# Layer-normed attention plus top-two routed mixture-of-experts, added to the input

A Trainium2 kernel in raw Bass, and a series of changes to it. Each change is traced through the code, then its result is given.

The kernel normalises 2048 tokens, transposes them, and splits each operand of the projections, the router and the gate and up products into a high and a low float32r part, so that three matmuls approximate one fp32 product. It then works through four blocks of 512 tokens: block 0 and block 3 are traced with Python integers and the two between run in a `Fori` loop on every engine. Each block does attention and the shared expert, while blocks 1 to 3 also work through 40 tiles of routed rows, which gpsimd scatters into `xs`, sync loads and stores back to `ys`, and gpsimd finally gathers. Tensor fills the eight PSUM banks `sc`, `gu_p`, `acc` and `misc`, and scalar and vector evacuate them. Explicit semaphores with running totals order every hand-over between engines and DMAs.

## The inputs

The reference program's inputs, by name, type and shape:

~~~text
L0_attn_x: float32 [8, 256, 128]
L0_attn_W_Q: float32 [128, 128]
L0_attn_W_K: float32 [128, 128]
L0_attn_W_V: float32 [128, 128]
L0_attn_W_O: float32 [128, 128]
L0_ffn_shared_gate: float32 [256, 128]
L0_ffn_shared_up: float32 [256, 128]
L0_ffn_shared_down: float32 [128, 256]
L0_ffn_gate_w: float32 [8, 128, 256]
L0_ffn_up_w: float32 [8, 128, 256]
L0_ffn_down_w: float32 [8, 256, 128]
L0_ffn_router_w: float32 [8, 128]
L0_ffn_routing_bias: float32 [8]
~~~

## The kernel

This version passes the check below.

~~~python
import concourse.bass as bass
from concourse import mybir
from contextlib import ExitStack
def attention_moe_kernel(nc, x, w_proj, w_gu, w_dn, r_bias, rope, pick, shapes, out, xs, ys):
    fp32 = mybir.dt.float32
    fr = mybir.dt.float32r
    i32 = mybir.dt.int32
    ALU = mybir.AluOpType
    ACT = mybir.ActivationFunctionType
    AX = mybir.AxisListType
    TOK, D = x.shape
    NE = 8
    NX = NE + 1
    BLK = 512
    NB = TOK // BLK
    T = TOK // 128
    TB = BLK // 128
    SEQ = 256
    HEADS, HD = 16, 8
    SCALE = HD ** -0.5
    EPS = 1e-5
    PV, PO, PR = 512, 640, 768
    WP = w_proj.shape[1]
    TERMS = 3 * HD
    TERMS_MAX = TERMS + 2
    NT = 40
    BATCHES = [0, 4, 4, 2]
    assert sum(BATCHES) * 4 == NT and NT * 128 == xs.shape[0]
    PER = BATCHES[1]
    with ExitStack() as ctx:
        def sb(name, shape, dt=fp32):
            return ctx.enter_context(nc.sbuf_tensor(name, shape, dt))
        def sem(name):
            return ctx.enter_context(nc.semaphore(name))
        xr = sb("xr", [128, T, 128])
        xh = sb("xh", [128, TOK], fr)
        xl = sb("xl", [128, TOK], fr)
        wp_h = sb("wp_h", [128, WP], fr)
        wp_l = sb("wp_l", [128, WP], fr)
        gu_h = sb("gu_h", [128, NX * 512], fr)
        gu_l = sb("gu_l", [128, NX * 512], fr)
        dn = sb("dn", [128, NX * 2 * 128])
        sel = sb("sel", [128, 16, 128], fr)
        rope_t = sb("rope_t", [128, 2, BLK])
        cst = sb("cst", [128, 256 + 1 + 16 + NT])
        v_all = sb("v_all", [128, T, 128])
        v_aug = sb("v_aug", [128, TB, HEADS, 32])
        qst = sb("qst", [128, 4, BLK], fr)
        kst = sb("kst", [128, 4, BLK], fr)
        mx = sb("mx", [128, 128])
        one = sb("one", [128, 128])
        nmh = sb("nmh", [64, 128], fr)
        nml = sb("nml", [64, 128], fr)
        pt = sb("pt", [128, 2, 4, 2, 512])
        sg = sb("sg", [128, 2, 512])
        hid = sb("hid", [128, 2, 512])
        t1 = sb("t1", [128, BLK])
        t2 = sb("t2", [128, BLK])
        vh = sb("vh", [128, 2, BLK], fr)
        vl = sb("vl", [128, 2, BLK], fr)
        cx = sb("cx", [128, 4, BLK])
        cn = sb("cn", [128, TB, 128])
        ch = sb("ch", [128, BLK], fr)
        cl = sb("cl", [128, BLK], fr)
        rc = sb("rc", [128, TB, 16])
        tile_buf = sb("tile_buf", [128, 2048])
        xth = sb("xth", [128, 2, 512], fr)
        xtl = sb("xtl", [128, 2, 512], fr)
        htb = sb("htb", [128, 2, 256])
        sm = sb("sm", [128, 4, T])
        w_tok = sb("w_tok", [128, 2, T])
        pos = sb("pos", [128, 2, T], i32)
        tile_e = sb("tile_e", [1, NT], i32)
        flat = pt.rearrange("p a b c d -> p (a b c d)")
        gu_raw = flat[:, 0:NX * 512]
        sel_raw = flat[:, NX * 512:NX * 512 + 2048].rearrange("p (a n) -> p a n", a=16)
        wp_raw = flat[:, NX * 512 + 2048:NX * 512 + 2048 + WP]
        cmp_ = hid.rearrange("p a n -> p (a n)").rearrange("p (f t e) -> p f t e", f=NE, t=T)
        cmp_n = hid.rearrange("p a n -> p (a n)")[:, 0:NE * 16].rearrange("p (e j) -> p e j", e=NE)
        cmp_t = hid.rearrange("p a n -> p (a n)")[:, 128:128 + NT * NE].rearrange("p (i e) -> p i e", e=NE)
        xn = tile_buf[:, :].rearrange("p (t d) -> p t d", t=T)
        xs_t = tile_buf[:, 0:1024].rearrange("p (a j d) -> p a j d", a=2, j=4)
        sg_t = tile_buf[:, 1024:1536].rearrange("p (a n) -> p a n", a=2)
        h_t = tile_buf[:, 1536:2048].rearrange("p (a n) -> p a n", a=2)
        y_got = gu_l.bitcast(fp32)[:, 512:NX * 512].rearrange("p (s t d) -> p s t d", s=2, t=T)
        spare = cx.rearrange("p a n -> p (a n)")
        yb = spare[:, 0:1024].rearrange("p (a n) -> p a n", a=2)
        rt = spare[:, 1024:1536].rearrange("p (a n) -> p a n", a=4)
        small = spare[:, 1536:1664].rearrange("p (a n) -> p a n", a=8)
        st = spare[:, 1664:1760].rearrange("p (t k) -> p t k", t=T)
        mv = spare[:, 1760:1792].rearrange("p (t k) -> p t k", t=T)
        rbias = spare[:, 1792:1800]
        rot = [(t1[:, :], t2[:, :]), (sg[:, 0, :], sg[:, 1, :])]
        fin = cn.rearrange("p t n -> p (t n)")
        ident, tri, kone = cst[:, 0:128], cst[:, 128:256], cst[:, 256:257]
        steps, ramp = cst[:, 257:273], cst[0:1, 273:273 + NT]
        sc = ctx.enter_context(nc.psum_tensor("sc", [128, 4, 512], fp32))
        gu_p = ctx.enter_context(nc.psum_tensor("gu_p", [128, 2, 512], fp32))
        acc = ctx.enter_context(nc.psum_tensor("acc", [128, 512], fp32))
        misc = ctx.enter_context(nc.psum_tensor("misc", [128, 512], fp32))
        def sems(names):
            return [sem(n) for n in names.split()]
        ld_x = [sem(f"ld_x{j}") for j in range(4)]
        ld_gu = [sem(f"ld_gu{j}") for j in range(3)]
        ld_xs = [sem(f"ld_xs{j}") for j in range(2)]
        ld_wp, ld_c, ld_rope, ld_sel, ld_dn, ld_rb = sems("ld_wp ld_c ld_rope ld_sel ld_dn ld_rb")
        dve_chain, mx0_ok, one_ok, zero_ok, xs0 = sems("dve_chain mx0_ok one_ok zero_ok xs0")
        var_ok, sd_ok, xn_ok, xt_ok, xh_ok, xl_ok = sems("var_ok sd_ok xn_ok xt_ok xh_ok xl_ok")
        wph_ok, wpl_ok, guh_ok, gul_ok, sel_ok, vone_ok = sems("wph_ok wpl_ok guh_ok gul_ok sel_ok vone_ok")
        rt_ok, lg_ok, en_ok, mask_ok, cnt_ok, pos_ok, te_ok, sent = sems("rt_ok lg_ok en_ok mask_ok cnt_ok pos_ok te_ok sent")
        v_ok, vall_ok = sems("v_ok vall_ok")
        proj_ok, rope_ok, qk_ok, vh_ok, vl_ok = sems("proj_ok rope_ok qk_ok vh_ok vl_ok")
        pick_ok, qst_ok, kst_ok, vaug_ok = sems("pick_ok qst_ok kst_ok vaug_ok")
        a_ok, mx_ok, mt_ok, nmh_ok, nml_ok, mrow_ok = sems("a_ok mx_ok mt_ok nmh_ok nml_ok mrow_ok")
        b_ok, ex_ok, pv_ok, cx_ok, ct_ok, rc_ok, cn_ok = sems("b_ok ex_ok pv_ok cx_ok ct_ok rc_ok cn_ok")
        cnt2_ok, ch_ok, cl_ok, f_ok, ft_ok, o_ok, st_out = sems("cnt2_ok ch_ok cl_ok f_ok ft_ok o_ok st_out")
        g_ok, u_ok, silu_ok, h_ok, down_ok = sems("g_ok u_ok silu_ok h_ok down_ok")
        tx_ok, txh_ok, txl_ok, tg_ok, ts_ok, th_ok = sems("tx_ok txh_ok txl_ok tg_ok ts_ok th_ok")
        tht_ok, tt_ok, tdn_ok, ty_ok = sems("tht_ok tt_ok tdn_ok ty_ok")
        y_st = [sem(f"y_st{j}") for j in range(2)]
        got = [sem(f"got{n}") for n in range(NB)]
        sum_ok = sem("sum_ok")
        x_v = x.rearrange("(t p) d -> p t d", p=128)
        out_v = out.rearrange("(t p) d -> p t d", p=128)
        xs_v = xs.rearrange("(i p) d -> p i d", p=128)
        ys_v = ys.rearrange("(i p) d -> p i d", p=128)
        def tok(n):
            return bass.ds(n * BLK, BLK)
        def after(eng, sem_, count):
            if not isinstance(count, int) or count > 0:
                eng.wait_ge(sem_, count)
        def bank_of(w, hb):
            return (4 * w + hb) % 4
        def tiles(n):
            return 4 * BATCHES[n] if isinstance(n, int) else 4 * PER
        def batch0(n):
            return sum(BATCHES[:n]) if isinstance(n, int) else (n - 1) * PER
        def rows_bank(b):
            return gu_p[:, 1, :] if b == 0 else acc[:, :]
        def stored(eng, it, b):
            eng.wait_ge(y_st[b % 2], (batch0(it) // 2 + b // 2 + 1) * 16 if isinstance(it, int) else (it - 1) * 8 * PER + (b // 2 + 1) * 16)
        block = ctx.enter_context(nc.Block())
        @block.sync
        def _(sp):
            for j in range(4):
                sp.dma_start(xr[:, 4 * j:4 * j + 4, :], x_v[:, 4 * j:4 * j + 4, :]).then_inc(ld_x[j], 16)
                if j == 0:
                    sp.dma_start(cst[:, :], shapes).then_inc(ld_c, 16)
            sp.dma_start(rbias[:, :], r_bias.rearrange("(a e) -> a e", a=1).to_broadcast([128, NE])).then_inc(ld_rb, 16)
            sp.dma_start(rope_t[:, :, :], rope).then_inc(ld_rope, 16)
            sp.wait_ge(zero_ok, 1)
            sp.dma_start(xs_v, mx[:, :].rearrange("p (a d) -> p a d", a=1).to_broadcast([128, NT, 128])).then_inc(xs0, 16)
            sp.dma_start(dn[:, :], w_dn).then_inc(ld_dn, 16)
            def load_rows(q, b):
                sp.dma_start(xs_t[:, b % 2, :, :], xs_v[:, bass.ds(q * 4, 4), :]).then_inc(ld_xs[b % 2], 16)
            def store_rows(q, b):
                sp.wait_ge(ty_ok, q + 1)
                sp.dma_start(ys_v[:, bass.ds(q * 4, 4), :], yb[:, b % 2, :].rearrange("p (j d) -> p j d", j=4)).then_inc(y_st[b % 2], 16)
            def body(it, last):
                for b in range(2, tiles(it) // 4):
                    sp.wait_ge(tx_ok, batch0(it) + b - 1)
                    load_rows(batch0(it) + b, b)
                for b in range(tiles(it) // 4):
                    store_rows(batch0(it) + b, b)
                sp.wait_ge(nml_ok, it + 1)
                sp.wait_ge(nmh_ok, it + 1)
                sp.dma_start(qst.bitcast(fp32)[TERMS:TERMS + 97:32, :, :], nmh.bitcast(fp32)[:, :]).then_inc(mrow_ok, 16)
                sp.dma_start(qst.bitcast(fp32)[TERMS + 1:TERMS + 98:32, :, :], nml.bitcast(fp32)[:, :]).then_inc(mrow_ok, 16)
                if not last:
                    if isinstance(it, int):
                        sp.wait_ge(sent, 16 * 2 * T)
                    for b in range(2):
                        load_rows(batch0(it + 1) + b, b)
            body(0, False)
            with sp.Fori(1, NB - 1) as it:
                body(it, False)
            body(NB - 1, True)
            for n in range(NB):
                sp.wait_ge(sum_ok, n + 1)
                sp.dma_start(out_v[:, n * TB:n * TB + TB, :], xr[:, n * TB:n * TB + TB, :]).then_inc(st_out, 16)
            sp.wait_ge(st_out, 16 * NB)
        @block.gpsimd
        def _(pool):
            def rope_sum(n, w):
                pool.wait_ge(rope_ok, n * 2 + w + 1)
                pool.tensor_tensor(rot[w][0], *rot[w], ALU.add).then_inc(qk_ok, 1)
            def low_part(n, w):
                pool.wait_ge(vh_ok, n * 2 + w + 1)
                pool.tensor_tensor(vl[:, w, :], rot[w][0], vh.bitcast(fp32)[:, w, :], ALU.subtract).then_inc(vl_ok, 1)
            def values(n):
                after(pool, pv_ok, n * 4)
                pool.tensor_copy(v_aug[:, :, :, 0:HD], v_all[:, bass.ds(n * TB, TB), :].rearrange("p t (h d) -> p t h d", d=HD)).then_inc(vaug_ok, 1)
            pool.memset(mx[:, :], 0.0).then_inc(zero_ok, 1)
            pool.memset(one[:, :], 1.0).then_inc(one_ok, 1)
            pool.memset(v_aug[:, :, :, :], 1.0).then_inc(vone_ok, 1)
            pool.wait_ge(wph_ok, 1)
            pool.tensor_tensor(wp_l[:, :], wp_raw, wp_h.bitcast(fp32)[:, :], ALU.subtract).then_inc(wpl_ok, 1)
            for e in range(NX):
                pool.wait_ge(guh_ok, e + 1)
                cols = slice(512 * e, 512 * e + 512)
                pool.tensor_tensor(gu_l[:, cols], gu_raw[:, cols], gu_h.bitcast(fp32)[:, cols], ALU.subtract).then_inc(gul_ok, 1)
                if e in (4, 6):
                    rope_sum(0, e // 2 - 2)
                    low_part(0, e // 2 - 2)
            pool.wait_ge(vone_ok, 1)
            pool.wait_ge(vall_ok, 4)
            values(0)
            pool.wait_ge(xs0, 16)
            pool.wait_ge(pos_ok, 1)
            def send(t):
                for s in range(2):
                    pool.indirect_dma_start(out=xs, out_offset=bass.IndirectOffsetOnAxis(ap=pos[:, s, t:t + 1], axis=0),
                                            in_=xn[:, t, :], in_offset=None).then_inc(sent, 16)
            def body(it, last):
                if not last:
                    rope_sum(it + 1, 0)
                    low_part(it + 1, 0)
                    rope_sum(it + 1, 1)
                    low_part(it + 1, 1)
                    values(it + 1)
            for t in range(13):
                send(t)
            body(0, False)
            for t in range(13, T):
                send(t)
            with pool.Fori(1, NB - 1) as it:
                body(it, False)
            stored(pool, NB - 1, 0)
            stored(pool, NB - 1, 1)
            for t in range(T):
                for s in range(2):
                    pool.indirect_dma_start(out=y_got[:, s, t, :], out_offset=None, in_=ys,
                                            in_offset=bass.IndirectOffsetOnAxis(ap=pos[:, s, t:t + 1], axis=0)).then_inc(got[t // TB], 16)
        @block.scalar
        def _(act):
            act.dma_start(wp_raw, w_proj).then_inc(ld_wp, 16)
            act.dma_start(sel_raw, pick).then_inc(ld_sel, 16)
            for j in range(3):
                cols = slice(1536 * j, 1536 * j + 1536)
                act.dma_start(gu_raw[:, cols], w_gu[:, cols]).then_inc(ld_gu[j], 16)
            act.wait_ge(ld_wp, 16)
            act.activation(wp_h[:, :], wp_raw, ACT.Copy).then_inc(wph_ok, 1)
            act.wait_ge(ld_sel, 16)
            act.activation(sel[:, :, :], sel_raw, ACT.Copy).then_inc(sel_ok, 1)
            act.wait_ge(var_ok, 1)
            act.activation(sm[:, 1, :], sm[:, 0, :], ACT.Sqrt).then_inc(sd_ok, 1)
            def gate_up_high(e):
                act.wait_ge(ld_gu[e // 3], 16)
                cols = slice(512 * e, 512 * e + 512)
                act.activation(gu_h[:, cols], gu_raw[:, cols], ACT.Copy).then_inc(guh_ok, 1)
            for e in range(3):
                gate_up_high(e)
            for j in range(4):
                act.wait_ge(xt_ok, j + 1)
                act.activation(xh[:, tok(j)], sc[:, j, :], ACT.Copy).then_inc(xh_ok, 1)
            for e in range(3, 5):
                gate_up_high(e)
            def high_part(n, w):
                act.wait_ge(qk_ok, n * 2 + w + 1)
                act.activation(vh[:, w, :], rot[w][0], ACT.Copy).then_inc(vh_ok, 1)
            def k_rows(n, hb):
                act.wait_ge(pick_ok, n * 8 + 4 + hb + 1)
                act.activation(kst[:, hb, :], sc[:, bank_of(1, hb), :], ACT.Identity, bias=kone).then_inc(kst_ok, 1)
            high_part(0, 0)
            act.wait_ge(lg_ok, 1)
            act.activation(rt[:, 1, :], rt[:, 0, :], ACT.Exp, scale=-1.0).then_inc(en_ok, 1)
            gate_up_high(5)
            gate_up_high(6)
            high_part(0, 1)
            for j in range(4):
                act.wait_ge(v_ok, j + 1)
                act.activation(v_all[:, 4 * j:4 * j + 4, :], sc[:, j, :], ACT.Copy).then_inc(vall_ok, 1)
            for hb in range(4):
                k_rows(0, hb)
            gate_up_high(7)
            gate_up_high(8)
            act.wait_ge(gul_ok, NX)
            def tile_high(it, b):
                q = batch0(it) + b
                act.wait_ge(tx_ok, q + 1)
                if b >= 2:
                    act.wait_ge(tg_ok, (q - 1) * 4)
                act.activation(xth[:, b % 2, :], rows_bank(b), ACT.Copy).then_inc(txh_ok, 1)
            def tile_silu(it, s):
                i = batch0(it) * 4 + s
                act.wait_ge(tg_ok, i + 1)
                if s >= 2:
                    act.wait_ge(th_ok, i - 1)
                act.activation(sg_t[:, s % 2, :], gu_p[:, s % 2, 0:256], ACT.Silu).then_inc(ts_ok, 1)
            def tile_hidden_t(it, s):
                i = batch0(it) * 4 + s
                act.wait_ge(tht_ok, i + 1)
                if s >= 2:
                    act.wait_ge(tdn_ok, i - 1)
                act.activation(htb[:, s % 2, :], acc[:, 0:256], ACT.Copy).then_inc(tt_ok, 1)
            def tile_out(it, b):
                q = batch0(it) + b
                act.wait_ge(tdn_ok, q * 4 + 4)
                if b >= 2:
                    stored(act, it, b - 2)
                else:
                    act.wait_ge(ct_ok, it * 4)
                act.activation(yb[:, b % 2, :], misc[:, :], ACT.Copy).then_inc(ty_ok, 1)
            def silu(it, u):
                act.wait_ge(g_ok, it * 2 + u + 1)
                act.wait_ge(vl_ok, it * 2 + 2)
                act.activation(sg[:, u, :], acc[:, :], ACT.Silu).then_inc(silu_ok, 1)
            def body(it, last):
                n = tiles(it)
                for s in range(n + 2 if n else 0):
                    if s < n:
                        tile_silu(it, s)
                    if 1 <= s <= n:
                        tile_hidden_t(it, s - 1)
                    if s % 4 == 1 and s >= 5:
                        tile_out(it, (s - 5) // 4)
                    if s % 4 == 2 and s // 4 + 1 < n // 4:
                        tile_high(it, s // 4 + 1)
                act.wait_ge(mt_ok, it + 1)
                after(act, mrow_ok, it * 32)
                act.activation(nmh[:, :], sc[0:64, 0, 0:128], ACT.Copy, scale=-1.0).then_inc(nmh_ok, 1)
                silu(it, 0)
                silu(it, 1)
                for p in range(16):
                    hb, g = p // 4, p % 4
                    act.wait_ge(b_ok, it * 16 + p + 1)
                    after(act, pv_ok, it * 4 + max(hb - 1, 0))
                    act.activation(pt[:, hb % 2, g, :, :], sc[:, 2 * (p % 2):2 * (p % 2) + 2, :], ACT.Exp, scale=SCALE).then_inc(ex_ok, 1)
                if not last:
                    tile_high(it + 1, 0)
                act.wait_ge(cnt2_ok, it + 1)
                act.activation(ch[:, :], misc[:, :], ACT.Copy).then_inc(ch_ok, 1)
                if not last:
                    for hb in range(4):
                        k_rows(it + 1, hb)
                act.wait_ge(down_ok, it + 1)
                act.activation(fin, acc[:, :], ACT.Copy).then_inc(f_ok, 1)
            body(0, False)
            with act.Fori(1, NB - 1) as it:
                body(it, False)
            body(NB - 1, True)
        @block.vector
        def _(dve):
            chain = [0]
            def link(ins):
                chain[0] += 1
                ins.then_inc(dve_chain, 1)
                dve.wait_ge(dve_chain, chain[0])
            for t in range(T):
                dve.wait_ge(ld_x[t // 4], 16)
                last_st = dve.bn_stats(st[:, t, :], xr[:, t, :])
            link(last_st)
            for t in range(T):
                last_mv = dve.bn_aggr(mv[:, t, :], st[:, t, :])
            link(last_mv)
            dve.tensor_scalar(sm[:, 0, :], mv[:, :, 1], EPS, None, ALU.add).then_inc(var_ok, 1)
            dve.wait_ge(sd_ok, 1)
            link(dve.reciprocal(sm[:, 2, :], sm[:, 1, :]))
            link(dve.tensor_tensor(sm[:, 1, :], sm[:, 2, :], sm[:, 2, :], ALU.mult))
            link(dve.tensor_tensor(sm[:, 3, :], sm[:, 1, :], sm[:, 0, :], ALU.mult))
            link(dve.tensor_scalar(sm[:, 1, :], sm[:, 3, :], -0.5, 1.5, ALU.mult, ALU.add))
            link(dve.tensor_tensor(sm[:, 3, :], sm[:, 1, :], sm[:, 2, :], ALU.mult))
            for t in range(T):
                dve.tensor_scalar(xn[:, t, :], xr[:, t, :], mv[:, t, 0:1], sm[:, 3, t:t + 1], ALU.subtract, ALU.mult).then_inc(xn_ok, 1)
            for j in range(4):
                dve.wait_ge(xh_ok, j + 1)
                dve.tensor_tensor(xl[:, tok(j)], sc[:, j, :], xh.bitcast(fp32)[:, tok(j)], ALU.subtract).then_inc(xl_ok, 1)
            def rotate(n, w):
                dve.wait_ge(proj_ok, n * 2 + w + 1)
                if w == 0:
                    after(dve, vl_ok, n * 2)
                elif not (isinstance(n, int) and n == 0):
                    dve.wait_ge(h_ok, n * 2)
                dve.tensor_tensor(rot[w][0], gu_p[:, 0, :], rope_t[:, 0, :], ALU.mult)
                dve.tensor_tensor(rot[w][1], gu_p[:, 1, :], rope_t[:, 1, :], ALU.mult).then_inc(rope_ok, 1)
            def high_part(n, w):
                dve.wait_ge(qk_ok, n * 2 + w + 1)
                dve.wait_ge(pick_ok, n * 8)
                dve.tensor_copy(vh[:, w, :], rot[w][0]).then_inc(vh_ok, 1)
            def q_rows(n, hb):
                dve.wait_ge(pick_ok, n * 8 + hb + 1)
                dve.tensor_copy(qst[:, hb, :], sc[:, bank_of(0, hb), :]).then_inc(qst_ok, 1)
            te = lambda a: a.rearrange("p (t e) -> p t e", t=T)
            et = lambda a: a.rearrange("p (e t) -> p e t", e=NE)
            per_t = lambda a: a.rearrange("p e t -> p t e")
            dve.wait_ge(ld_rope, 16)
            rotate(0, 0)
            dve.wait_ge(rt_ok, 1)
            dve.wait_ge(ld_rb, 16)
            bias_b = rbias[:, :].rearrange("p (a e) -> p a e", a=1).to_broadcast([128, T, NE])
            dve.tensor_tensor(te(rt[:, 0, :]), te(misc[:, 0:128]), bias_b, ALU.add).then_inc(lg_ok, 1)
            rotate(0, 1)
            dve.wait_ge(en_ok, 1)
            link(dve.tensor_scalar(rt[:, 2, :], rt[:, 1, :], 1.0, None, ALU.add))
            link(dve.reciprocal(rt[:, 3, :], rt[:, 2, :]))
            prob = te(rt[:, 3, :])
            for f in range(NE):
                own = prob[:, :, f:f + 1]
                if f > 0:
                    last_c = dve.tensor_tensor(cmp_[:, f, :, 0:f], own.to_broadcast([128, T, f]), prob[:, :, 0:f], ALU.is_gt)
                last_c = dve.tensor_tensor(cmp_[:, f, :, f:NE], own.to_broadcast([128, T, NE - f]), prob[:, :, f:NE], ALU.is_ge)
            link(last_c)
            link(dve.tensor_reduce(te(rt[:, 0, :]), cmp_.rearrange("p f t e -> p t e f"), AX.X, ALU.add))
            dve.tensor_scalar(per_t(et(rt[:, 1, :])), te(rt[:, 0, :]), 2.5, None, ALU.is_lt).then_inc(mask_ok, 1)
            for hb in range(4):
                q_rows(0, hb)
            dve.wait_ge(mask_ok, 1)
            link(dve.tensor_tensor(per_t(et(rt[:, 2, :])), per_t(et(rt[:, 1, :])), prob, ALU.mult))
            link(dve.tensor_reduce(small[:, 0, :], per_t(et(rt[:, 2, :])), AX.X, ALU.add))
            link(dve.reciprocal(small[:, 1, :], small[:, 0, :]))
            share = small[:, 1, :].rearrange("p (a t) -> p a t", a=1).to_broadcast([128, NE, T])
            link(dve.tensor_tensor(et(rt[:, 2, :]), et(rt[:, 2, :]), share, ALU.mult))
            dve.wait_ge(cnt_ok, 1)
            counts, upto, place = rt[:, 3, :], rt[:, 0, :], hid.rearrange("p a n -> p (a n)")
            link(dve.tensor_copy(counts, misc[:, 128:256]))
            link(dve.tensor_tensor_scan(upto, one[:, :], counts, 0.0, ALU.mult, ALU.add))
            n_e, nt_e, end_e, base_e = (small[:, 2 + k, 0:NE] for k in range(4))
            link(dve.tensor_reduce(n_e, et(counts), AX.X, ALU.add))
            over = n_e.rearrange("p (e a) -> p e a", a=1).to_broadcast([128, NE, 16])
            limit = steps.rearrange("p (a j) -> p a j", a=1).to_broadcast([128, NE, 16])
            link(dve.tensor_tensor(cmp_n, over, limit, ALU.is_gt))
            link(dve.tensor_reduce(nt_e, cmp_n, AX.X, ALU.add))
            link(dve.tensor_tensor_scan(end_e, one[:, 0:NE], nt_e, 0.0, ALU.mult, ALU.add))
            ends = end_e[0:1].rearrange("p (a e) -> p a e", a=1).to_broadcast([1, NT, NE])
            link(dve.tensor_tensor(cmp_t[0:1], ends, ramp.rearrange("p (i a) -> p i a", a=1).to_broadcast([1, NT, NE]), ALU.is_le))
            link(dve.tensor_reduce(place[0:1, 512:512 + NT], cmp_t[0:1], AX.X, ALU.add))
            dve.tensor_scalar(tile_e[:, :], place[0:1, 512:512 + NT], float(NE - 1), 1.0, ALU.min, ALU.add).then_inc(te_ok, 1)
            link(dve.tensor_tensor(base_e, end_e, nt_e, ALU.subtract))
            link(dve.scalar_tensor_tensor(out=base_e, in0=base_e, scalar=128.0, in1=n_e, op0=ALU.mult, op1=ALU.add))
            link(dve.tensor_tensor(base_e, base_e, et(upto)[:, :, T - 1], ALU.subtract))
            link(dve.tensor_tensor(upto, upto, counts, ALU.subtract))
            link(dve.tensor_tensor(upto, misc[:, 0:128], upto, ALU.add))
            link(dve.tensor_tensor(et(upto), et(upto), base_e.rearrange("p (e a) -> p e a", a=1).to_broadcast([128, NE, T]), ALU.add))
            link(dve.tensor_tensor(upto, upto, rt[:, 1, :], ALU.mult))
            link(dve.tensor_reduce(small[:, 6, :], per_t(et(upto)), AX.X, ALU.max))
            link(dve.tensor_reduce(small[:, 7, :], per_t(et(upto)), AX.X, ALU.add))
            dve.tensor_copy(pos[:, 1, :], small[:, 6, :])
            dve.tensor_tensor(pos[:, 0, :], small[:, 7, :], small[:, 6, :], ALU.subtract).then_inc(pos_ok, 1)
            def token_weights():
                later = small[:, 6, :].rearrange("p (a t) -> p a t", a=1).to_broadcast([128, NE, T])
                for s, op in enumerate((ALU.is_lt, ALU.is_ge)):
                    link(dve.tensor_tensor(et(counts), et(upto), later, op))
                    link(dve.tensor_tensor(counts, counts, rt[:, 2, :], ALU.mult))
                    link(dve.tensor_reduce(w_tok[:, s, :], per_t(et(counts)), AX.X, ALU.add))
            token_weights()
            def tile_low(it, b):
                dve.wait_ge(txh_ok, batch0(it) + b + 1)
                dve.tensor_tensor(xtl[:, b % 2, :], rows_bank(b), xth.bitcast(fp32)[:, b % 2, :], ALU.subtract).then_inc(txl_ok, 1)
            def tile_hidden(it, s):
                i = batch0(it) * 4 + s
                dve.wait_ge(ts_ok, i + 1)
                if s >= 2:
                    dve.wait_ge(tht_ok, i - 1)
                dve.tensor_tensor(h_t[:, s % 2, :], gu_p[:, s % 2, 256:512], sg_t[:, s % 2, :], ALU.mult).then_inc(th_ok, 1)
            def hidden(it, u):
                dve.wait_ge(silu_ok, it * 2 + u + 1)
                dve.wait_ge(u_ok, it * 2 + u + 1)
                dve.tensor_tensor(hid[:, u, :], misc[:, :], sg[:, u, :], ALU.mult).then_inc(h_ok, 1)
            def maxima(it, a):
                dve.wait_ge(a_ok, it * 16 + a + 1)
                dve.tensor_reduce(mx[:, 4 * a:4 * a + 4], sc[:, 2 * (a % 2):2 * (a % 2) + 2, :].rearrange("p b (q k) -> p (b q) k", q=2),
                                  AX.X, ALU.max).then_inc(mx_ok, 1)
            def body(it, last):
                n = tiles(it)
                for s in range(16):
                    if s < n:
                        tile_hidden(it, s)
                    if s == 0:
                        if isinstance(it, int) and it == 0:
                            dve.wait_ge(xs0, 16)
                        after(dve, mt_ok, it)
                    maxima(it, s)
                    if s < n and s % 4 == 2 and s // 4 + 1 < n // 4:
                        tile_low(it, s // 4 + 1)
                dve.wait_ge(nmh_ok, it + 1)
                dve.scalar_tensor_tensor(out=nml[:, :], in0=sc[0:64, 0, 0:128], scalar=-1.0, in1=nmh.bitcast(fp32)[:, :],
                                         op0=ALU.mult, op1=ALU.subtract).then_inc(nml_ok, 1)
                if not last:
                    rotate(it + 1, 0)
                hidden(it, 0)
                if not last:
                    high_part(it + 1, 0)
                hidden(it, 1)
                if not last:
                    rotate(it + 1, 1)
                    high_part(it + 1, 1)
                if n:
                    stored(dve, it, n // 4 - 2)
                    stored(dve, it, n // 4 - 1)
                for hb in range(4):
                    dve.wait_ge(pv_ok, it * 4 + hb + 1)
                    after(dve, ct_ok, it * 4)
                    dve.tensor_copy(cx[:, hb, :], (acc, misc)[hb % 2][:, :]).then_inc(cx_ok, 1)
                    if last and hb > 0:
                        combine(hb - 1)
                if not last:
                    tile_low(it + 1, 0)
                after(dve, ft_ok, it)
                for t in range(TB):
                    dve.wait_ge(ct_ok, it * 4 + t + 1)
                    by_head = sc[:, t, :].rearrange("p (b g c) -> p b g c", g=4, c=32)
                    dve.reciprocal(rc[:, t, :].rearrange("p (b g) -> p b g", g=4), by_head[:, :, :, HD]).then_inc(rc_ok, 1)
                    dve.wait_ge(rc_ok, it * 4 + t + 1)
                    dve.tensor_tensor(cn[:, t, :].rearrange("p (g b d) -> p b g d", g=4, b=4), by_head[:, :, :, 0:HD],
                                      rc[:, t, :].rearrange("p (b g a) -> p b g a", g=4, a=1).to_broadcast([128, 4, 4, HD]),
                                      ALU.mult).then_inc(cn_ok, 1)
                dve.wait_ge(ch_ok, it + 1)
                dve.tensor_tensor(cl[:, :], misc[:, :], ch.bitcast(fp32)[:, :], ALU.subtract).then_inc(cl_ok, 1)
                if not last:
                    for hb in range(4):
                        q_rows(it + 1, hb)
                dve.wait_ge(ft_ok, it + 1)
                mine = xr[:, bass.ds(it * TB, TB), :]
                dve.tensor_tensor(mine, misc[:, :].rearrange("p (t d) -> p t d", t=TB), mine, ALU.add).then_inc(o_ok, 1)
            def combine(n):
                dve.wait_ge(got[n], 16 * 2 * TB)
                dve.wait_ge(o_ok, n + 1)
                for s in range(2):
                    for t in range(n * TB, n * TB + TB):
                        last_s = dve.scalar_tensor_tensor(out=xr[:, t, :], in0=y_got[:, s, t, :], scalar=w_tok[:, s, t:t + 1],
                                                          in1=xr[:, t, :], op0=ALU.mult, op1=ALU.add)
                    if s == 0:
                        link(last_s)
                last_s.then_inc(sum_ok, 1)
            body(0, False)
            with dve.Fori(1, NB - 1) as it:
                body(it, False)
            body(NB - 1, True)
            combine(NB - 1)
        @block.tensor
        def _(pe):
            def three(dst, lhs_h, lhs_l, rhs_h, rhs_l, start=True, stop=True):
                pe.matmul(dst, lhs_h, rhs_h, start=start, stop=False)
                pe.matmul(dst, lhs_h, rhs_l, start=False, stop=False)
                return pe.matmul(dst, lhs_l, rhs_h, start=False, stop=stop)
            def wp(c, n=128):
                return wp_h[:, c:c + n], wp_l[:, c:c + n]
            def project(n, w):
                for s in range(2):
                    last = three(gu_p[:, s, :], *wp((2 * w + s) * 128), xh[:, tok(n)], xl[:, tok(n)])
                last.then_inc(proj_ok, 1)
            def pick_rows(n):
                for w in range(2):
                    pe.wait_ge(vl_ok, n * 2 + w + 1)
                    for hb in range(4):
                        if w == 1:
                            pe.wait_ge(qst_ok, n * 4 + hb + 1)
                        dst = sc[:, bank_of(w, hb), :]
                        pe.matmul(dst, sel[:, 8 * w + hb, :], vh[:, w, :], start=True, stop=False)
                        pe.matmul(dst, sel[:, 8 * w + 4 + hb, :], vl[:, w, :], start=False, stop=True).then_inc(pick_ok, 1)
            pe.wait_ge(ld_c, 16)
            for j in range(4):
                for t in range(4 * j, 4 * j + 4):
                    pe.wait_ge(xn_ok, t + 1)
                    last = pe.transpose(sc[:, j, (t % 4) * 128:(t % 4) * 128 + 128], xn[:, t, :], ident)
                last.then_inc(xt_ok, 1)
            pe.wait_ge(wpl_ok, 1)
            pe.wait_ge(xl_ok, 1)
            project(0, 0)
            for t in range(T):
                pe.wait_ge(xl_ok, t // 4 + 1)
                cols = slice(128 * t, 128 * t + 128)
                last = three(misc[:, NE * t:NE * t + NE], xh[:, cols], xl[:, cols], *wp(PR, NE))
            last.then_inc(rt_ok, 1)
            pe.wait_ge(rope_ok, 1)
            project(0, 1)
            for j in range(4):
                for t in range(4 * j, 4 * j + 4):
                    cols = slice(128 * t, 128 * t + 128)
                    last = three(sc[:, j, (t % 4) * 128:(t % 4) * 128 + 128], xh[:, cols], xl[:, cols], *wp(PV))
                last.then_inc(v_ok, 1)
            pe.wait_ge(mask_ok, 1)
            pe.wait_ge(one_ok, 1)
            pe.matmul(misc[:, 0:128], tri, rt[:, 1, :], start=True, stop=True)
            pe.matmul(misc[:, 128:256], one[:, :], rt[:, 1, :], start=True, stop=True).then_inc(cnt_ok, 1)
            pe.wait_ge(vall_ok, 4)
            pe.wait_ge(sel_ok, 1)
            pick_rows(0)
            pe.wait_ge(ld_dn, 16)
            pe.wait_ge(gul_ok, NX)
            pe.wait_ge(te_ok, 1)
            pe.wait_ge(pos_ok, 1)
            def gate_up(it, u):
                if u == 1:
                    pe.wait_ge(silu_ok, it * 2 + 1)
                elif tiles(it):
                    pe.wait_ge(tt_ok, batch0(it) * 4 + tiles(it))
                three(acc[:, :], gu_h[:, u * 128:u * 128 + 128], gu_l[:, u * 128:u * 128 + 128],
                      xh[:, tok(it)], xl[:, tok(it)]).then_inc(g_ok, 1)
                if u == 1:
                    pe.wait_ge(h_ok, it * 2 + 1)
                elif tiles(it):
                    pe.wait_ge(ty_ok, batch0(it) + tiles(it) // 4)
                else:
                    pe.wait_ge(pos_ok, 1)
                o = 256 + u * 128
                three(misc[:, :], gu_h[:, o:o + 128], gu_l[:, o:o + 128],
                      xh[:, tok(it)], xl[:, tok(it)]).then_inc(u_ok, 1)
            def down(it, u):
                pe.matmul(acc[:, :], dn[:, u * 128:u * 128 + 128], hid[:, u, :], start=(u == 0), stop=False)
            def tile_rows(it, b):
                q = batch0(it) + b
                pe.wait_ge(ld_xs[b % 2], (q // 2 + 1) * 16 if isinstance(it, int) else (it - 1) * 8 * PER + (b // 2 + 1) * 16)
                if b == 0:
                    pe.wait_ge(rope_ok, it * 2 + 2)
                else:
                    pe.wait_ge(tt_ok, batch0(it) * 4 + 4 * b - 2)
                for j in range(4):
                    last = pe.transpose(rows_bank(b)[:, j * 128:j * 128 + 128], xs_t[:, b % 2, j, :], ident)
                last.then_inc(tx_ok, 1)
            def expert(it, s):
                return pe.value_load(tile_e[0:1, bass.ds(batch0(it) * 4 + s, 1)], min_val=1, max_val=NE)
            def tile_gate_up(it, s):
                i, b, j = batch0(it) * 4 + s, s // 4, s % 4
                e = expert(it, s)
                if j == 0:
                    pe.wait_ge(txl_ok, batch0(it) + b + 1)
                if s < 2:
                    pe.wait_ge(txl_ok, batch0(it) + 1)
                else:
                    pe.wait_ge(th_ok, i - 1)
                cols = bass.ds(e * 512, 512)
                three(gu_p[:, s % 2, :], xth[:, b % 2, j * 128:j * 128 + 128], xtl[:, b % 2, j * 128:j * 128 + 128],
                      gu_h[:, cols], gu_l[:, cols]).then_inc(tg_ok, 1)
            def tile_turn(it, s):
                i = batch0(it) * 4 + s
                pe.wait_ge(th_ok, i + 1)
                if s == 0:
                    pe.wait_ge(f_ok, it)
                elif s % 4 == 2 and s // 4 + 1 < tiles(it) // 4:
                    pe.wait_ge(txl_ok, batch0(it) + (s + 2) // 4 + 1)
                else:
                    pe.wait_ge(tt_ok, i)
                for c in range(2):
                    last = pe.transpose(acc[:, c * 128:c * 128 + 128], h_t[:, s % 2, c * 128:c * 128 + 128], ident)
                last.then_inc(tht_ok, 1)
            def tile_down(it, s):
                i, b, j = batch0(it) * 4 + s, s // 4, s % 4
                e = expert(it, s)
                pe.wait_ge(tt_ok, i + 1)
                if s == 0:
                    pe.wait_ge(o_ok, it)
                elif j == 0:
                    pe.wait_ge(ty_ok, batch0(it) + b)
                for c in range(2):
                    last = pe.matmul(misc[:, j * 128:j * 128 + 128], htb[:, s % 2, c * 128:c * 128 + 128],
                                     dn[:, bass.ds(e * 256 + c * 128, 128)], start=(c == 0), stop=(c == 1))
                last.then_inc(tdn_ok, 1)
            def scores(it, a):
                g, hb = a // 4, a % 4
                if a >= 2:
                    pe.wait_ge(mx_ok, it * 16 + a - 1)
                rows = slice(32 * g, 32 * g + TERMS)
                for b in range(2):
                    for qt in range(2):
                        q0 = b * SEQ + qt * 128
                        last = pe.matmul(sc[:, 2 * (a % 2) + b, qt * SEQ:qt * SEQ + SEQ], qst[rows, hb, q0:q0 + 128],
                                         kst[rows, hb, b * SEQ:b * SEQ + SEQ], start=True, stop=True)
                last.then_inc(a_ok, 1)
            def scores_t(it, p):
                hb, g = p // 4, p % 4
                if p >= 2:
                    pe.wait_ge(ex_ok, it * 16 + p - 1)
                rows = slice(32 * g, 32 * g + TERMS_MAX)
                for b in range(2):
                    for kt in range(2):
                        k0 = b * SEQ + kt * 128
                        last = pe.matmul(sc[:, 2 * (p % 2) + b, kt * SEQ:kt * SEQ + SEQ], kst[rows, hb, k0:k0 + 128],
                                         qst[rows, hb, b * SEQ:b * SEQ + SEQ], start=True, stop=True)
                last.then_inc(b_ok, 1)
            def context(it, hb, b, kt):
                bank = (acc, misc)[hb % 2]
                if (b, kt) == (0, 0):
                    pe.wait_ge(ex_ok, it * 16 + 4 * hb + 4)
                    context_bank(it, hb)
                for g in range(4):
                    last = pe.matmul(bank[32 * g:32 * g + 32, b * SEQ:b * SEQ + SEQ], v_aug[:, 2 * b + kt, 4 * g + hb, :],
                                     pt[:, hb % 2, g, b, kt * SEQ:kt * SEQ + SEQ], start=(kt == 0), stop=(kt == 1))
                if (b, kt) == (1, 1):
                    last.then_inc(pv_ok, 1)
            def context_bank(it, hb):
                if hb == 0:
                    pe.wait_ge(vaug_ok, it + 1)
                    pe.wait_ge(silu_ok, it * 2 + 2)
                elif hb == 1:
                    pe.wait_ge(h_ok, it * 2 + 2)
                else:
                    pe.wait_ge(cx_ok, it * 4 + hb - 1)
            def body(it, last_block):
                n = tiles(it)
                pe.wait_ge(qst_ok, it * 4 + 4)
                pe.wait_ge(kst_ok, it * 4 + 4)
                for s in range(18):
                    if s < n:
                        tile_gate_up(it, s)
                    if s < 16:
                        scores(it, s)
                    if s == 16:
                        pe.wait_ge(mx_ok, it * 16 + 16)
                        pe.transpose(sc[:, 0, 0:128], mx[:, :], ident).then_inc(mt_ok, 1)
                    if 1 <= s <= n:
                        tile_turn(it, s - 1)
                    if 2 <= s <= n + 1:
                        tile_down(it, s - 2)
                    if s < n and s % 4 == 2 and s // 4 + 1 < n // 4:
                        tile_rows(it, s // 4 + 1)
                if not last_block:
                    if n:
                        pe.wait_ge(th_ok, batch0(it) * 4 + n)
                    project(it + 1, 0)
                gate_up(it, 0)
                if not last_block:
                    pe.wait_ge(rope_ok, (it + 1) * 2 + 1)
                    project(it + 1, 1)
                gate_up(it, 1)
                pe.wait_ge(mrow_ok, it * 32 + 32)
                pe.wait_ge(nml_ok, it + 1)
                for p in range(16):
                    scores_t(it, p)
                    if p >= 4:
                        context(it, p // 4 - 1, p // 2 % 2, p % 2)
                for b in range(2):
                    for kt in range(2):
                        context(it, 3, b, kt)
                pe.wait_ge(cx_ok, it * 4 + 3)
                down(it, 0)
                down(it, 1)
                if not last_block:
                    tile_rows(it + 1, 0)
                pe.wait_ge(cx_ok, it * 4 + 4)
                for t in range(TB):
                    for hb in range(4):
                        last = pe.transpose(sc[:, t, hb * 128:hb * 128 + 128], cx[:, hb, t * 128:t * 128 + 128], ident)
                    last.then_inc(ct_ok, 1)
                for t in range(TB):
                    pe.wait_ge(cn_ok, it * 4 + t + 1)
                    last = pe.transpose(misc[:, t * 128:t * 128 + 128], cn[:, t, :], ident)
                last.then_inc(cnt2_ok, 1)
                if not last_block:
                    pick_rows(it + 1)
                pe.wait_ge(cl_ok, it + 1)
                three(acc[:, :], *wp(PO), ch[:, :], cl[:, :], start=False).then_inc(down_ok, 1)
                pe.wait_ge(f_ok, it + 1)
                for t in range(TB):
                    last = pe.transpose(misc[:, t * 128:t * 128 + 128], fin[:, t * 128:t * 128 + 128], ident)
                last.then_inc(ft_ok, 1)
            body(0, False)
            with pe.Fori(1, NB - 1) as it:
                body(it, False)
            body(NB - 1, True)
def _rope_tables():
    import numpy as np
    hd, seq = 8, 256
    inv = (1.0 / np.float32(10000.0) ** (np.arange(0, hd, 2, dtype=np.float32) / np.float32(hd))).astype(np.float32)
    ang = np.outer(np.arange(seq, dtype=np.float32), inv).astype(np.float32)
    cos, sin = np.cos(ang), np.sin(ang)
    table = np.zeros((128, 2, 512), np.float32)
    for e in range(128):
        i = (e % hd) // 2
        table[e, 0] = np.tile(cos[:, i], 2)
        table[e, 1] = np.tile(sin[:, i], 2) * (1.0 if e % 2 else -1.0)
    return table
def _row_picks():
    import numpy as np
    pick = np.zeros((128, 4, 4, 128), np.float32)
    parts = [(0, 1), (2,), (0, 2), (1,)]
    for kind, terms in enumerate(parts):
        for hb in range(4):
            for g in range(4):
                for d in range(8):
                    for j in terms:
                        pick[8 * (4 * g + hb) + d, kind, hb, 32 * g + 8 * j + d] = 1.0
    ones = np.zeros((128, 1), np.float32)
    for g in range(4):
        ones[32 * g + 24:32 * g + 26] = 1.0
    return pick.reshape(128, 16, 128), ones
def kernel(**inputs):
    import numpy as np
    import concourse.bacc as _bacc
    from concourse import mybir as _mybir
    from concourse.bass_utils import run_bass_kernel_spmd as _run
    g = {k.replace("L0_attn_", "").replace("L0_ffn_", ""): np.asarray(v) for k, v in inputs.items()}
    swap = np.arange(128).reshape(64, 2)[:, ::-1].reshape(-1)
    w_proj = np.concatenate([g["W_Q"].T, g["W_Q"][swap].T, g["W_K"].T, g["W_K"][swap].T, g["W_V"].T, g["W_O"].T,
                             g["router_w"].T], axis=1)
    gate = np.concatenate([g["shared_gate"].T[None], g["gate_w"]], axis=0)
    up = np.concatenate([g["shared_up"].T[None], g["up_w"]], axis=0)
    w_gu = np.concatenate([gate, up], axis=2).transpose(1, 0, 2).reshape(128, -1)
    down = np.concatenate([g["shared_down"].T[None], g["down_w"]], axis=0)
    w_dn = down.reshape(9, 2, 128, 128).transpose(2, 0, 1, 3).reshape(128, -1)
    pick, ones = _row_picks()
    arrays = {
        "in_x": g["x"].reshape(2048, 128), "in_w_proj": w_proj, "in_w_gu": w_gu, "in_w_dn": w_dn,
        "in_r_bias": g["routing_bias"], "in_rope": _rope_tables(), "in_pick": pick,
        "in_shapes": np.concatenate([np.eye(128), np.triu(np.ones((128, 128)), 1), ones,
                                     np.tile(128.0 * np.arange(16), (128, 1)),
                                     np.tile(np.arange(40.0), (128, 1))], axis=1).astype(np.float32),
    }
    arrays = {n: np.ascontiguousarray(a) for n, a in arrays.items()}
    nc = _bacc.Bacc("TRN2", target_bir_lowering=False, num_devices=1)
    args = [nc.dram_tensor(n, a.shape, _mybir.dt.from_np(a.dtype), kind="ExternalInput").ap() for n, a in arrays.items()]
    out = nc.dram_tensor("out_0", (2048, 128), _mybir.dt.float32, kind="ExternalOutput").ap()
    xs, ys = (nc.dram_tensor(n, (40 * 128, 128), _mybir.dt.float32).ap() for n in ("sorted_rows", "sorted_results"))
    attention_moe_kernel(nc, *args, out, xs, ys)
    r = _run(nc, [arrays], core_ids=[0])
    return r.results[0]["out_0"].reshape(8, 256, 128)
~~~

## The check

Each version is built for the chip and then run in the instruction-level simulator with its race detector on. The run must end, and the outputs must be finite and agree with the reference within bounds. A version can fail by a data race (a PSUM bank conflict among them), a semaphore race, a deadlock, NaN or inf, wrong values, a read of memory that it has not written, or a refusal by the build. The simulator fills memory that was never written with NaN and refuses most reads of bytes that still belong to an earlier tile.

## Change 1, to the kernel above

~~~diff
--- before.py
+++ after.py
@@ -217,12 +217,13 @@
                     low_part(it + 1, 0)
                     rope_sum(it + 1, 1)
                     low_part(it + 1, 1)
+                    if isinstance(it, int):
+                        for t in range(13, T):
+                            send(t)
                     values(it + 1)
             for t in range(13):
                 send(t)
             body(0, False)
-            for t in range(13, T):
-                send(t)
             with pool.Fori(1, NB - 1) as it:
                 body(it, False)
             stored(pool, NB - 1, 0)
~~~

The scatters of the last three token tiles, `send(13)` to `send(15)`, move from after the gpsimd `body(0, False)` to inside it, ahead of `values(1)`. Two things are to be checked: whether each `send(t)` is still traced exactly once, so that `sent` reaches `16 * 2 * T`, and whether no wait ahead of the moved sends depends on work that sync issues only after its `sent` wait.

On gpsimd, `body` receives a Python integer only in `body(0, False)`. The `pool.Fori(1, NB - 1)` loop passes a register, and no `body(NB - 1, True)` is traced there. `isinstance(it, int)` therefore admits `range(13, T)` once, after `for t in range(13)`. Each `send(t)` issues two scatters of 16, so 16 tiles give 512, which equals `16 * 2 * T`. The loads that lead to `h_t` being written over `xn` tiles 13 to 15 stand behind that `sent` wait, so the scatters read intact rows.

Ahead of the moved sends stand the waits for `rope_ok` 3 and 4 and `vh_ok` 3 and 4. They rest on `rotate(1, w)`, vector's `high_part(1, w)`, `project(1, w)`, `hidden(0, u)` and `silu(0, u)`. Since `tiles(0)` is 0, tensor runs its share before `tile_rows(1, 0)`, its first wait on `ld_xs`. Scalar runs its share before `tile_high(1, 0)`, and vector before `tile_low(1, 0)`. Nothing there needs a load issued after `sent`. The sends also no longer queue behind the `pv_ok` wait of `values(1)`, so no circle forms.

Verdict: it passes the check.

Result: the version passed the check.

## Change 2, to the kernel above

~~~diff
--- before.py
+++ after.py
@@ -116,8 +116,7 @@
         cnt2_ok, ch_ok, cl_ok, f_ok, ft_ok, o_ok, st_out = sems("cnt2_ok ch_ok cl_ok f_ok ft_ok o_ok st_out")
         g_ok, u_ok, silu_ok, h_ok, down_ok = sems("g_ok u_ok silu_ok h_ok down_ok")
         tx_ok, txh_ok, txl_ok, tg_ok, ts_ok, th_ok = sems("tx_ok txh_ok txl_ok tg_ok ts_ok th_ok")
-        tht_ok, tt_ok, tdn_ok, ty_ok = sems("tht_ok tt_ok tdn_ok ty_ok")
-        y_st = [sem(f"y_st{j}") for j in range(2)]
+        tht_ok, tt_ok, tdn_ok, ty_ok, y_st = sems("tht_ok tt_ok tdn_ok ty_ok y_st")
         got = [sem(f"got{n}") for n in range(NB)]
         sum_ok = sem("sum_ok")
         x_v = x.rearrange("(t p) d -> p t d", p=128)
@@ -137,8 +136,6 @@
             return sum(BATCHES[:n]) if isinstance(n, int) else (n - 1) * PER
         def rows_bank(b):
             return gu_p[:, 1, :] if b == 0 else acc[:, :]
-        def stored(eng, it, b):
-            eng.wait_ge(y_st[b % 2], (batch0(it) // 2 + b // 2 + 1) * 16 if isinstance(it, int) else (it - 1) * 8 * PER + (b // 2 + 1) * 16)
         block = ctx.enter_context(nc.Block())
         @block.sync
         def _(sp):
@@ -155,7 +152,7 @@
                 sp.dma_start(xs_t[:, b % 2, :, :], xs_v[:, bass.ds(q * 4, 4), :]).then_inc(ld_xs[b % 2], 16)
             def store_rows(q, b):
                 sp.wait_ge(ty_ok, q + 1)
-                sp.dma_start(ys_v[:, bass.ds(q * 4, 4), :], yb[:, b % 2, :].rearrange("p (j d) -> p j d", j=4)).then_inc(y_st[b % 2], 16)
+                sp.dma_start(ys_v[:, bass.ds(q * 4, 4), :], yb[:, b % 2, :].rearrange("p (j d) -> p j d", j=4)).then_inc(y_st, 16)
             def body(it, last):
                 for b in range(2, tiles(it) // 4):
                     sp.wait_ge(tx_ok, batch0(it) + b - 1)
@@ -169,6 +166,8 @@
                 if not last:
                     if isinstance(it, int):
                         sp.wait_ge(sent, 16 * 2 * T)
+                    else:
+                        sp.wait_ge(y_st, it * 16 * PER)
                     for b in range(2):
                         load_rows(batch0(it + 1) + b, b)
             body(0, False)
@@ -225,8 +224,7 @@
                 send(t)
             with pool.Fori(1, NB - 1) as it:
                 body(it, False)
-            stored(pool, NB - 1, 0)
-            stored(pool, NB - 1, 1)
+            pool.wait_ge(y_st, 16 * NT // 4)
             for t in range(T):
                 for s in range(2):
                     pool.indirect_dma_start(out=y_got[:, s, t, :], out_offset=None, in_=ys,
@@ -297,7 +295,7 @@
                 q = batch0(it) + b
                 act.wait_ge(tdn_ok, q * 4 + 4)
                 if b >= 2:
-                    stored(act, it, b - 2)
+                    act.wait_ge(y_st, (q - 1) * 16)
                 else:
                     act.wait_ge(ct_ok, it * 4)
                 act.activation(yb[:, b % 2, :], misc[:, :], ACT.Copy).then_inc(ty_ok, 1)
@@ -485,8 +483,7 @@
                     rotate(it + 1, 1)
                     high_part(it + 1, 1)
                 if n:
-                    stored(dve, it, n // 4 - 2)
-                    stored(dve, it, n // 4 - 1)
+                    dve.wait_ge(y_st, (batch0(it) + n // 4) * 16)
                 for hb in range(4):
                     dve.wait_ge(pv_ok, it * 4 + hb + 1)
                     after(dve, ct_ok, it * 4)
~~~

The two store semaphores `y_st[0]` and `y_st[1]` become one `y_st`, with every wait rewritten as a running total and one wait added in sync's loop. Two things are to be checked: whether `y_st` at `(q - 1) * 16` in `tile_out` means that store `q - 2` has finished with its half of `yb`, and whether the totals awaited by sync, gpsimd and vector equal the stores issued by then.

`tile_out` fills `yb[:, b % 2, :]`, and `store_rows(q, b)` reads that half once `ty_ok` reaches `q + 1`. In the first loop trip `batch0(it)` is 0, so b = 2 waits for `(q - 1) * 16` = 16 before it rewrites half 0. The copy for b = 1 waited only for `tdn_ok` and `ct_ok`, so sync may already have stores 0 and 1 in flight, both adding to `y_st`. The Trainium skill ("DMA: Bandwidth & Descriptors") states that each engine posts its own +1 and that a later DMA's early completions can fill an earlier one's count. Sixteen may hold two posts from one engine and none from another, so it does not show that store 0 has finished reading.

The totals elsewhere do match. Sync waits for 64 and 128 after 4 and 8 stores. Vector waits for 64, 128 and 160, gpsimd for 160, which is ten stores. Sync's added wait keeps the next block's stores behind each total. The race is the wait for 16 in `tile_out`: the activation may overwrite half 0 under store 0.

Verdict: it fails with a semaphore race.

Result: the version failed with a semaphore race.

~~~text
SemaphoreRace: Activation (I-720) waits for semaphore $186 y_st >= 16, which can be met by SP (I-107) (incremented it to 16) and also by SP (I-115) (incremented it to 32): on hardware the wait may pass after either.
~~~

## Change 3, on top of change 1

~~~diff
--- before.py
+++ after.py
@@ -137,6 +137,10 @@
             return sum(BATCHES[:n]) if isinstance(n, int) else (n - 1) * PER
         def rows_bank(b):
             return gu_p[:, 1, :] if b == 0 else acc[:, :]
+        def late(n):
+            return isinstance(n, int) and n == NB - 1
+        def shared_banks(n, u):
+            return (gu_p[:, 0, :], gu_p[:, 1, :]) if late(n) and u == 1 else (acc[:, :], misc[:, :])
         def stored(eng, it, b):
             eng.wait_ge(y_st[b % 2], (batch0(it) // 2 + b // 2 + 1) * 16 if isinstance(it, int) else (it - 1) * 8 * PER + (b // 2 + 1) * 16)
         block = ctx.enter_context(nc.Block())
@@ -305,7 +309,7 @@
             def silu(it, u):
                 act.wait_ge(g_ok, it * 2 + u + 1)
                 act.wait_ge(vl_ok, it * 2 + 2)
-                act.activation(sg[:, u, :], acc[:, :], ACT.Silu).then_inc(silu_ok, 1)
+                act.activation(sg[:, u, :], shared_banks(it, u)[0], ACT.Silu).then_inc(silu_ok, 1)
             def body(it, last):
                 n = tiles(it)
                 for s in range(n + 2 if n else 0):
@@ -321,13 +325,16 @@
                 after(act, mrow_ok, it * 32)
                 act.activation(nmh[:, :], sc[0:64, 0, 0:128], ACT.Copy, scale=-1.0).then_inc(nmh_ok, 1)
                 silu(it, 0)
-                silu(it, 1)
+                if not last:
+                    silu(it, 1)
                 for p in range(16):
                     hb, g = p // 4, p % 4
                     act.wait_ge(b_ok, it * 16 + p + 1)
                     after(act, pv_ok, it * 4 + max(hb - 1, 0))
                     act.activation(pt[:, hb % 2, g, :, :], sc[:, 2 * (p % 2):2 * (p % 2) + 2, :], ACT.Exp, scale=SCALE).then_inc(ex_ok, 1)
-                if not last:
+                if last:
+                    silu(it, 1)
+                else:
                     tile_high(it + 1, 0)
                 act.wait_ge(cnt2_ok, it + 1)
                 act.activation(ch[:, :], misc[:, :], ACT.Copy).then_inc(ch_ok, 1)
@@ -456,7 +463,7 @@
             def hidden(it, u):
                 dve.wait_ge(silu_ok, it * 2 + u + 1)
                 dve.wait_ge(u_ok, it * 2 + u + 1)
-                dve.tensor_tensor(hid[:, u, :], misc[:, :], sg[:, u, :], ALU.mult).then_inc(h_ok, 1)
+                dve.tensor_tensor(hid[:, u, :], shared_banks(it, u)[1], sg[:, u, :], ALU.mult).then_inc(h_ok, 1)
             def maxima(it, a):
                 dve.wait_ge(a_ok, it * 16 + a + 1)
                 dve.tensor_reduce(mx[:, 4 * a:4 * a + 4], sc[:, 2 * (a % 2):2 * (a % 2) + 2, :].rearrange("p b (q k) -> p (b q) k", q=2),
@@ -476,13 +483,11 @@
                 dve.wait_ge(nmh_ok, it + 1)
                 dve.scalar_tensor_tensor(out=nml[:, :], in0=sc[0:64, 0, 0:128], scalar=-1.0, in1=nmh.bitcast(fp32)[:, :],
                                          op0=ALU.mult, op1=ALU.subtract).then_inc(nml_ok, 1)
-                if not last:
-                    rotate(it + 1, 0)
                 hidden(it, 0)
                 if not last:
+                    hidden(it, 1)
+                    rotate(it + 1, 0)
                     high_part(it + 1, 0)
-                hidden(it, 1)
-                if not last:
                     rotate(it + 1, 1)
                     high_part(it + 1, 1)
                 if n:
@@ -494,7 +499,9 @@
                     dve.tensor_copy(cx[:, hb, :], (acc, misc)[hb % 2][:, :]).then_inc(cx_ok, 1)
                     if last and hb > 0:
                         combine(hb - 1)
-                if not last:
+                if last:
+                    hidden(it, 1)
+                else:
                     tile_low(it + 1, 0)
                 after(dve, ft_ok, it)
                 for t in range(TB):
@@ -682,9 +689,9 @@
             def context_bank(it, hb):
                 if hb == 0:
                     pe.wait_ge(vaug_ok, it + 1)
-                    pe.wait_ge(silu_ok, it * 2 + 2)
+                    pe.wait_ge(silu_ok, it * 2 + (1 if late(it) else 2))
                 elif hb == 1:
-                    pe.wait_ge(h_ok, it * 2 + 2)
+                    pe.wait_ge(h_ok, it * 2 + (1 if late(it) else 2))
                 else:
                     pe.wait_ge(cx_ok, it * 4 + hb - 1)
             def body(it, last_block):
@@ -705,19 +712,23 @@
                         tile_down(it, s - 2)
                     if s < n and s % 4 == 2 and s // 4 + 1 < n // 4:
                         tile_rows(it, s // 4 + 1)
-                if not last_block:
-                    if n:
-                        pe.wait_ge(th_ok, batch0(it) * 4 + n)
-                    project(it + 1, 0)
                 gate_up(it, 0)
                 if not last_block:
-                    pe.wait_ge(rope_ok, (it + 1) * 2 + 1)
-                    project(it + 1, 1)
-                gate_up(it, 1)
+                    gate_up(it, 1)
                 pe.wait_ge(mrow_ok, it * 32 + 32)
                 pe.wait_ge(nml_ok, it + 1)
                 for p in range(16):
                     scores_t(it, p)
+                    if p == 1:
+                        if n:
+                            pe.wait_ge(th_ok, batch0(it) * 4 + n)
+                        if last_block:
+                            gate_up(it, 1)
+                        else:
+                            project(it + 1, 0)
+                    if p == 2 and not last_block:
+                        pe.wait_ge(rope_ok, (it + 1) * 2 + 1)
+                        project(it + 1, 1)
                     if p >= 4:
                         context(it, p // 4 - 1, p // 2 % 2, p % 2)
                 for b in range(2):
@@ -725,7 +736,8 @@
                         context(it, 3, b, kt)
                 pe.wait_ge(cx_ok, it * 4 + 3)
                 down(it, 0)
-                down(it, 1)
+                if not last_block:
+                    down(it, 1)
                 if not last_block:
                     tile_rows(it + 1, 0)
                 pe.wait_ge(cx_ok, it * 4 + 4)
@@ -740,6 +752,8 @@
                 if not last_block:
                     pick_rows(it + 1)
                 pe.wait_ge(cl_ok, it + 1)
+                if last_block:
+                    down(it, 1)
                 three(acc[:, :], *wp(PO), ch[:, :], cl[:, :], start=False).then_inc(down_ok, 1)
                 pe.wait_ge(f_ok, it + 1)
                 for t in range(TB):
~~~

The last block's second shared-expert half moves later, with `silu` and `hidden` taking its banks from `shared_banks`, and the other blocks' `project` calls move into the `scores_t` loop. Two things are to be checked: whether the last block's `gate_up(it, 1)` writes the banks that `silu` and `hidden` read, and whether `cl_ok` orders the last `hidden(it, 1)` before `down(it, 1)` reads `hid`.

`gate_up` is not edited: for either `u` its products go to `acc[:, :]` and `misc[:, :]`. In block 3 `late(it)` holds, so `shared_banks(it, 1)` gives `silu` the bank `gu_p[:, 0, :]` and `hidden` the bank `gu_p[:, 1, :]`. `tiles(3)` is 8 and no `project` follows, so those banks still hold the routed outputs of `tile_gate_up` for s = 6 and s = 7. `g_ok` and `u_ok` reach 8 as awaited, and tensor no longer writes `gu_p`, so nothing hangs or races. The real second half in `acc` and `misc` is overwritten, unread, by `context` with hb = 0 and 1.

On vector, `hidden(it, 1)` precedes four reciprocals, four multiplications and the subtraction that raises `cl_ok`. The Trainium skill ("PSUM — Partial Sum Buffer") calls VectorE's queue strict FIFO, and tensor waits for `cl_ok` 4 before `down(it, 1)`. That order holds, but the `hid[:, 1, :]` it delivers is one routed tile's SiLU times another tile's outputs. The 512 tokens of the last block receive a wrong shared-expert term.

Verdict: it gives wrong values.

Result: the version gave wrong values.

~~~text
output 0 (8, 256, 128): relative error 1.875e-01 (under 2e-2 is asked for); farthest at (7, 100, 11): 6.259830951690674 for -4.818411827087402
~~~

## Change 4, to the kernel above

~~~diff
--- before.py
+++ after.py
@@ -724,7 +724,8 @@
                         context(it, 3, b, kt)
                 pe.wait_ge(cx_ok, it * 4 + 3)
                 down(it, 0)
-                down(it, 1)
+                if not last_block:
+                    down(it, 1)
                 if not last_block:
                     tile_rows(it + 1, 0)
                 pe.wait_ge(cx_ok, it * 4 + 4)
@@ -739,6 +740,8 @@
                 if not last_block:
                     pick_rows(it + 1)
                 pe.wait_ge(cl_ok, it + 1)
+                if last_block:
+                    down(it, 1)
                 three(acc[:, :], *wp(PO), ch[:, :], cl[:, :], start=False).then_inc(down_ok, 1)
                 pe.wait_ge(f_ok, it + 1)
                 for t in range(TB):
~~~

In the last block alone, `down(it, 1)` moves from directly after `down(it, 0)` to after the `cl_ok` wait, just ahead of the `wp(PO)` matmuls. Two things are to be checked: whether nothing writes `acc` or clears its written-bits between `down(it, 0)` and the moved `down(it, 1)`, and whether `hid[:, 1, :]` is complete and still unmodified when the moved matmul reads it.

`down(3, 0)` opens its group in `acc` with `start=True` after `cx_ok` 15, so vector's last copy out of `acc`, for hb = 2, is done. Until the moved call, tensor transposes `cx` into `sc` and `cn` into `misc`; `tile_rows` and `pick_rows` are skipped in the last block. The Trainium skill ("PSUM — Partial Sum Buffer") states that a starting matmul clears written-bits only in its own 2 KiB bank, and `acc` is a bank apart from those. Its 512 columns keep their bits, so `down(3, 1)` with `start=False` adds. Scalar's next read of `acc` waits for `down_ok` 4, raised by the later `wp(PO)` matmuls.

`hidden(3, 1)` raises `h_ok` to 8, and `context_bank` with hb = 1 has already waited for `it * 2 + 2` = 8 on tensor. After it vector writes `cx`, `xr`, `rc`, `cn` and `cl`, never `hid`, and no further block follows. `hid[:, 1, :]` is thus complete and unchanged. `cl_ok` rests on `ch_ok`, `cnt2_ok` and `cn_ok`, none of which needs `down(3, 1)`, so the moved call is reached.

Verdict: it passes the check.

Result: the version passed the check.
